# A change to a kernel

A Trainium2 kernel in raw Bass. Each change is traced through the code before it is run; then its result is given, and at the end why.

## The inputs

From the reference program:

~~~python
kernel_name = 'mk_gnn_preln_d4_gnn_r16_dd09b7'
~~~

The reference program's inputs, by name, type and shape:

~~~text
x: float32 [6250, 128]
src: int32 [106250]
dst: int32 [106250]
edge_type_500: int32 [106250]
L0_gnn_rel_emb: float32 [500, 128]
L0_gnn_W_neighbor: float32 [128, 128]
L0_gnn_loop_weight: float32 [128, 128]
L1_gnn_W_in: float32 [128, 256]
L1_gnn_b_in: float32 [256]
L1_gnn_router_W: float32 [3, 512, 8]
L1_gnn_router_b: float32 [3, 8]
L1_gnn_weak_W: float32 [3, 4, 256, 256]
L1_gnn_weak_b: float32 [3, 4, 256]
L1_gnn_strong_W1: float32 [3, 4, 256, 512]
L1_gnn_strong_b1: float32 [3, 4, 512]
L1_gnn_strong_W2: float32 [3, 4, 512, 256]
L1_gnn_strong_b2: float32 [3, 4, 256]
L1_gnn_conf_W: float32 [3, 256, 1]
L1_gnn_conf_b: float32 [3, 1]
L1_gnn_W_out: float32 [256, 128]
L1_gnn_b_out: float32 [128]
L2_gnn_W1: float32 [128, 128]
L2_gnn_b1: float32 [128]
L2_gnn_W2: float32 [128, 1]
L2_gnn_b2: float32 [1]
L2_gnn_W4: float32 [128, 128]
L2_gnn_b4: float32 [128]
L3_gnn_Wl: float32 [3, 128, 128]
L3_gnn_bl: float32 [3, 128]
L3_gnn_Wr: float32 [3, 128, 128]
~~~

## The kernel

This version passes the check below. Parts that the changes do not touch are left out, as marked.

~~~python
import concourse.bass as bass
from concourse import mybir
from contextlib import ExitStack, contextmanager
N = 6250
E = 106250
D = 128
H = 256
RELS = 500
NE = 8
NW = 4
P = 128
GROUP = 4
WIN = 64
RING = 16
# ... lines 15 to 21 stand in the diff
GCOLS = SETS * P
NB = -(-N // P) + 1
SPARE_BLOCK = NB - 1
NPAD = NB * P
SPARE = SPARE_BLOCK * P
# ... lines 27 to 29 left out
BIASES = 2 * NW * H
NODE_BLOCKS = NB - 1
TINY = 16
TINY_BLOCKS = NODE_BLOCKS * P // TINY
LANES = 3
FINE = 32
CHUNKS = 7
BLOCKS_PER_CHUNK = NODE_BLOCKS // CHUNKS
HALF_COLS = BLOCKS_PER_CHUNK * P // 2
BATCH = 7
# ... lines 40 to 42 left out
LANE_TARGETS = ((0, 11), (3, 16), (10, 16))
# ... lines 44 to 51 left out
B16 = mybir.dt.bfloat16
PARTS = 3
YH = 2 * D
# ... lines 55 to 59 left out
AX = mybir.AxisListType
@contextmanager
def phase(nc, bank, *names, pool_dmas=()):
    assert len(names) <= len(bank), len(names)
# ... lines 64 to 70 left out
def turns(eng, first, end):
    yield from range(first, end)
class Chain:
    def __init__(self, eng, sem):
        self.eng, self.sem, self.n = eng, sem, 0
# ... lines 76 to 79 left out
class Results:
    def __init__(self, sem, names):
        self.sem, self.names = sem, names.split()
        assert len(set(self.names)) == len(self.names)
    def at(self, name, i):
# ... lines 85 to 87 left out
class Maker:
    def __init__(self, eng, mine, i):
        self.eng, self.mine, self.i, self.next = eng, mine, i, 0
# ... lines 91 to 96 left out
    def need(self, results, name):
        self.eng.wait_ge(results.sem, results.at(name, self.i))
# ... lines 99 to 101 left out
        self.eng.nop(nofuse=True)
def gnn_kernel(nc, t, out):
    ctx = ExitStack()
    with ctx:
# ... lines 106 to 110 left out
        gathered = [ctx.enter_context(nc.semaphore(f"gathered{k}")) for k in range(RING)]
        for some in (bank, gathered):
# ... lines 113 to 121 left out
        rows256 = [dram(f"rows256_{k}", [NPAD, H]) for k in range(2)]
        parts128 = [dram(f"parts128_{k}", [NPAD, PARTS * D], B16) for k in range(2)]
        parts256 = [dram(f"parts256_{k}", [NPAD, PARTS * H], B16) for k in range(2)]
        rows_yh = dram("rows_yh", [NPAD, YH])
        parts_yb = dram("parts_yb", [NPAD, PARTS * D], B16)
# ... lines 127 to 152 left out
        zeros = sb("zeros", [P, P])
# ... lines 154 to 157 left out
        far = sb("far", [1, 3], I32)
# ... lines 159 to 162 left out
        def setup():
            with ExitStack() as tmp:
                ip = tmp.enter_context(psum("setup_ps", [P, 8, 512]))
                stage = acc[:, :, :].rearrange("p a n -> p (a n)")
                at = [0]
                def part(n, rows=P):
                    at[0] += n
                    return stage[0:rows, at[0] - n:at[0]]
# ... lines 171 to 176 left out
                basef = part(GCOLS, 1)
                minr = part(STEPS, 1)
# ... lines 179 to 190 left out
                with phase(nc, bank, "zeroed", "loaded", "filled", "pool_own", "consts", "own_s", "masked",
# ... lines 192 to 224 left out
                    def _(pool):
# ... lines 226 to 228 left out
                        nc.gpsimd.memset(zeros[:, :], 0.0)
# ... lines 230 to 235 left out
                        nc.gpsimd.iota(stepr, pattern=[[1, STEPS]], base=0, channel_multiplier=0,
# ... lines 237 to 252 left out
                    def _(dve):
# ... lines 254 to 259 left out
                        own(nc.vector.tensor_reduce(least, v, AX.X, ALU.min))
                        own(nc.vector.tensor_reduce(most, v, AX.X, ALU.max))
                        own(nc.vector.tensor_tensor(v, v, least.unsqueeze(2).to_broadcast([P, SETS, ROW]), ALU.subtract))
                        own(nc.vector.tensor_tensor(most, most, least, ALU.subtract))
                        own(nc.vector.tensor_reduce(span, most, AX.X, ALU.max))
                        dve.wait_ge(transposed, 1)
                        nc.vector.tensor_copy(wini, ip[0:SETS, 6, 0:P]).then_inc(spilled, 1)
                        for k, dst in ((0, src_idx), (1, rel), (2, types)):
                            for a in range(SETS):
                                own(nc.vector.tensor_copy(
                                    dst[:, a * ROW:(a + 1) * ROW].rearrange("p (g q) -> p q g", q=GROUP),
                                    ip[:, SETS * k + a, :].rearrange("p (q g) -> p q g", q=GROUP)))
                        own(nc.vector.tensor_reduce(morer, ip[0:1, 7, 0:P], AX.X, ALU.max))
                        own(nc.vector.tensor_copy(spani, morer))
                        own(nc.vector.tensor_scalar(more[0:1, 0:1], spani, WIN.bit_length() - 1, None,
                                                    ALU.logical_shift_right))
                        own(nc.vector.tensor_copy(mayber, more[0:1, 0:1]))
# ... lines 277 to 284 stand in the diff
                        own(nc.vector.tensor_reduce(lastr, touch, AX.X, ALU.max))
                        own(nc.vector.tensor_tensor(lastr, lastr, br, ALU.subtract))
                        own(nc.vector.tensor_tensor_scan(timer, lastr, lastr, 0.0, ALU.max, ALU.max))
                        own(nc.vector.tensor_tensor(timer, timer, br, ALU.add))
                        own(nc.vector.tensor_scalar(mayber, mayber, float(2 * STEPS), 1.0, ALU.mult, ALU.add))
                        own(nc.vector.tensor_scalar(timer, timer, mayber, None, ALU.add))
                        own(nc.vector.tensor_tensor(hit, timer.unsqueeze(1).to_broadcast([1, STEPS, NB]),
                                                    stepr.unsqueeze(2).to_broadcast([1, STEPS, NB]), ALU.is_equal))
                        own(nc.vector.tensor_reduce(tailr, hit.rearrange("o s b -> o (s b)"), AX.X, ALU.add))
                        own(nc.vector.tensor_copy(tail_start[0:1, :], tailr))
                        own(nc.vector.tensor_scalar(br, br, float(-SPARE_BLOCK), None, ALU.add))
                        own(nc.vector.tensor_tensor(hit, hit, br.unsqueeze(1).to_broadcast([1, STEPS, NB]), ALU.mult))
                        own(nc.vector.tensor_reduce(blockr, hit, AX.X, ALU.add))
                        nc.vector.tensor_scalar(step_block[0:1, :], blockr, float(SPARE_BLOCK), None, ALU.add)
# ... lines 299 to 311 left out
        def first_norm():
            with ExitStack() as tmp:
# ... lines 314 to 321 left out
                with phase(nc, bank, "own_s", "var_s", "root", "scaled", "h_done", "first", "second", "left", "third",
                           "stored") as (block, sems):
                    own_s, var_s, root, scaled, h_done, first, second, left, third, stored = sems
                    @block.vector
                    def _(dve):
# ... lines 327 to 343 left out
                        for q in range(parts):
                            some = slice(q * per, (q + 1) * per)
                            dve.wait_ge(first, q + 1)
                            nc.vector.tensor_tensor(r_nodes[:, some, :], h_nodes[:, some, :], cut[:, some, 0, :],
                                                    ALU.subtract).then_inc(left, 1)
                            dve.wait_ge(second, q + 1)
                            nc.vector.tensor_tensor(cut[:, some, 2, :], r_nodes[:, some, :], cut[:, some, 1, :],
                                                    ALU.subtract).then_inc(third, 1)
                    @block.scalar
                    def _(act):
# ... lines 354 to 356 left out
                        for q in range(parts):
                            with act.Fori(q * per, (q + 1) * per) as b:
                                one = bass.ds(b, 1)
                                nc.scalar.activation(h_nodes[:, one, :].rearrange("p b d -> p (b d)"),
                                                     x_nodes[:, one, :].rearrange("p b d -> p (b d)"),
                                                     ACT.Relu, bias=shift[:, one], scale=rstd[:, one]).then_inc(h_done, 1)
                            some = slice(q * per, (q + 1) * per)
                            act.wait_ge(h_done, per * (q + 1))
                            nc.scalar.copy(cut[:, some, 0, :], h_nodes[:, some, :]).then_inc(first, 1)
                            act.wait_ge(left, q + 1)
                            nc.scalar.copy(cut[:, some, 1, :], r_nodes[:, some, :]).then_inc(second, 1)
                    @block.sync
                    def _(sp):
                        for q in range(parts):
                            some = slice(q * per, (q + 1) * per)
                            nodes = slice(q * per * P, (q + 1) * per * P)
                            sp.wait_ge(h_done, per * (q + 1))
                            sp.dma_start(rows128[0][nodes, :].rearrange("(b p) d -> p b d", p=P),
                                         h_nodes[:, some, :]).then_inc(stored, 16)
                            sp.wait_ge(third, q + 1)
                            sp.dma_start(parts128[0][nodes, :].rearrange("(b p) d -> p b d", p=P),
                                         cut[:, some, :, :].rearrange("p b c d -> p b (c d)")).then_inc(stored, 16)
                        sp.wait_ge(stored, 32 * parts)
# ... lines 380 to 394 left out
        def next_round():
            with phase(nc, bank, "none") as (block, _sems):
                @block.vector
                def _(dve):
                    nc.vector.tensor_scalar(iota_row[:, :], iota_row[:, :], float(WIN), None, ALU.add)
                    nc.vector.tensor_scalar(iota_col[:, :], iota_col[:, :], float(WIN), None, ALU.add)
                    nc.vector.tensor_scalar(win[0:1, :], win[0:1, :], WIN, SPARE, ALU.add, ALU.min)
        def edge_pass(table, width, work, edge_net=None, prologue=None):
            first_round()
            n_sums = 2
            rounds = nc.values_load(more[0:1, 0:1], min_val=0, max_val=NPAD // WIN) + 1
            with ExitStack() as tmp:
                ring = tmp.enter_context(sbuf("ring", [P, RING, YH], FP) if edge_net
                                         else sbuf("ring", [P, RING, PARTS * width], B16))
                onehot = tmp.enter_context(sbuf("onehot", [P, 2, HALF, WIN], FP if edge_net else B16))
                idx = tmp.enter_context(sbuf("idx", [P, 2, HALF], I32))
                sums = tmp.enter_context(psum("sums", [P, 2, 512]))
                bufs = work.buffers(tmp)
# ... lines 413 to 415 left out
                if edge_net:
                    (w2, b2) = edge_net
                    onehot_t = tmp.enter_context(sbuf("onehot_t", [WIN, 2, HALF * P], B16))
                    relb = tmp.enter_context(sbuf("relb", [WIN, 2, HALF * P]))
                    ywin = tmp.enter_context(sbuf("ywin", [WIN, GROUPS, PARTS * D], B16))
# ... lines 421 to 425 left out
                    names += ["rel_loaded0", "rel_loaded1", "z_done", "net_own", "dot_done", "weight_done",
                              "weighted"] + [f"ywin_loaded{g}" for g in range(GROUPS)]
                def programs(block, sems, loop):
                    sem = dict(zip(names, sems))
                    tiles_done, added, finished = sem["tiles_done"], sem["added"], sem["finished"]
# ... lines 431 to 442 stand in the diff
                        def when_due(load):
                            return load if work.LATE and eng is not nc.sync else load()
                        def block_at(i):
                            return eng.value_load(step_block[0:1, bass.ds(i, 1)], min_val=0, max_val=SPARE_BLOCK)
                        if loop == "edges":
# ... lines 448 to 468 stand in the diff
                            work.credits(eng)
                            with eng.Fori(0, LAST + 1 - start) as i:
                                b = nc.s_assert_within(start + i, 0, LAST, skip_runtime_bounds_check_because="i ends at LAST")
                                for _ in work.part(eng, i, when_due(lambda: b), None):
                                    pass
                                if work.LATE:
                                    for _ in work.late_part(eng, i, b):
                                        pass
                    BANKS_FREE = 2
                    @block.gpsimd
# ... lines 479 to 485 stand in the diff
                                    pool.wait_ge(idx_ready, i * 2 + (h + 1))
                                pool.wait_ge(tiles_done, i * RING + (k + 1))
                                pool.nop(nofuse=True)
                                nc.gpsimd.indirect_dma_start(
                                    ring[:, k, :], None, table,
# ... lines 491 to 493 left out
                    def _(act):
# ... lines 495 to 497 left out
                        def load_targets(i, h):
                            act.dma_start(relb[:, h, :].rearrange("p (g j) -> p g j", j=ROW),
                                          rel_rows[bass.ds(i * GROUPS + h * 2, 2), :].unsqueeze(0).to_broadcast((WIN, 2, ROW))
                                          ).then_inc(sem[f"rel_loaded{h}"], 16)
                        def load_window(i, g):
                            w = act.value_load(win[0:1, bass.ds(i * GROUPS + g, 1)], min_val=0, max_val=SPARE)
                            act.wait_ge(tiles_done, i * RING + GROUP * (g + 1))
                            act.dma_start(ywin[:, g, :], parts_yb[bass.ds(w, WIN), :]).then_inc(sem[f"ywin_loaded{g}"], 16)
# ... lines 506 to 508 left out
                        def tile(i, k):
                            g, q = divmod(k, GROUP)
                            if k % HALF == stage_at:
# ... lines 512 to 514 left out
                                stage(i, k // HALF, (i + 1) * RING + k // HALF * HALF)
                            if edge_net and q == 0:
                                if g % 2 == 0:
                                    load_rel(i + 1, g // 2)
                                load_window(i + (g + 2) // GROUPS, (g + 2) % GROUPS)
                                act.wait_ge(sem["dot_done"], i * GROUPS + (g + 1))
# ... lines 521 to 524 left out
                                stage(0, h, h * HALF)
                            if edge_net:
                                for k in range(2):
                                    load_targets(0, k)
                                    load_window(0, k)
# ... lines 530 to 537 stand in the diff
                            prologue(sp, sem["small_loaded"], sem["large_loaded"], sem["down_loaded"])
                        over(sp, lambda i, k: None)
                    @block.vector
                    def _(dve):
                        def one_hots(i, h):
                            dve.wait_ge(tiles_done, i * RING + HALF * (h + 1))
                            cols = rel[:, bass.ds(i * RING + h * HALF, HALF)].unsqueeze(2).to_broadcast([P, HALF, WIN])
                            places = iota_row[:, :].unsqueeze(1).to_broadcast([P, HALF, WIN])
                            if edge_net:
                                dve.wait_ge(sem[f"rel_loaded{h}"], i * 16 + 16)
# ... lines 548 to 550 left out
                        def dots(i, g):
                            n = i * (2 * GROUPS) + 2 * g
                            k = g * GROUP
                            dve.wait_ge(sem["z_done"], i * GROUPS + (g + 1))
# ... lines 555 to 562 left out
                            nc.vector.tensor_reduce(dot[:, g % 2, :], hidden[:, :, :], AX.X,
                                                    ALU.add).then_inc(sem["dot_done"], 1)
                        def tile(i, k, ahead=True):
                            g, q = divmod(k, GROUP)
                            if edge_net and q == 0:
                                dve.wait_ge(sem["weight_done"], i * GROUPS + (g + 1))
                                dve.wait_ge(tiles_done, i * RING + GROUP * (g + 3))
# ... lines 570 to 577 left out
                            if edge_net and (ahead or g < GROUPS - 1):
                                dots(i + (g + 1) // GROUPS, (g + 1) % GROUPS)
                            w = dve.value_load(win[0:1, bass.ds(i * GROUPS + g, 1)], min_val=0, max_val=SPARE)
                            dve.wait_ge(tiles_done, i * RING + (GROUP * (g + 1) + RING))
                            dve.wait_ge(added, i * GROUPS + (g + 2))
# ... lines 583 to 600 left out
                    def _(pe):
                        def tile_sum(ap, lhs, rhs, first, last=False):
                            return nc.tensor.matmul(ap, lhs, rhs, start=first, stop=last, skip_group_check=True)
                        def hidden_net(i, k):
# ... lines 605 to 608 left out
                            if q == 0:
                                pe.wait_ge(sem[f"ywin_loaded{g}"], i * 16 + 16)
# ... lines 611 to 615 left out
                        def net_tile(i, k, ahead=True):
# ... lines 617 to 623 left out
                            pe.wait_ge(added, i * GROUPS + (g + 1))
                            pe.wait_ge(sem["weighted"], i * GROUPS + (g + 1))
# ... lines 626 to 630 left out
                        def tile(i, k):
# ... lines 632 to 634 left out
                            if q == 0:
                                pe.wait_ge(added, i * GROUPS + (g + 1))
# ... lines 637 to 649 left out
                        if loop == "edges":
                            pe.sem_inc(tiles_done, RING)
# ... lines 652 to 664 left out
        class Work:
# ... lines 666 to 689 left out
            def part(self, eng, i, b, added):
                for e, f in ((nc.tensor, self.on_pe), (nc.scalar, self.on_act), (nc.vector, self.on_dve), (nc.sync, self.on_sp)):
                    if e is eng:
                        if not self.LATE:
                            eng.wait_ge(self.sem["finished"], i + 1)
                        yield from f(eng, Maker(eng, self.results(eng)[0], i), i, b, added)
# ... lines 696 to 703 left out
            def loads(self, m, pairs):
                m.apart()
                for dst, src in pairs:
                    m.eng.dma_start(dst, src).then_inc(self.sem["block_in"], 16)
# ... lines 708 to 713 left out
            def stored(self, m, stores):
                m.apart()
                for dst, src in stores:
                    m.eng.dma_start(dst, src).then_inc(self.sem["block_out"], 16)
# ... lines 718 to 745 left out
        def rows_of(table, b, lo=0, hi=None):
            return table[bass.ds(b * P, P), lo:(hi or table.shape[1])]
        class Layer0(Work):
# ... lines 749 to 791 left out
            def on_dve(self, dve, m, i, b, added):
# ... lines 793 to 818 left out
                m.done("next_row", nc.vector.tensor_tensor(s["row"][:, :], p["pc"][:, 0:H], self.b_in, ALU.add), wait=True)
# ... lines 820 to 839 left out
        class Layer1(Work):
# ... lines 841 to 1042 left out
            def late_pe(self, pe, m, i, b, routed):
# ... lines 1044 to 1054 left out
                if routed:
                    pe.wait_ge(self.dve.sem, self.dve.at("logits_sb", i + 1))
# ... lines 1057 to 1222 left out
                def part(name, shape, dt=FP):
                    return tmp.enter_context(sbuf(name, shape, dt))
# ... lines 1225 to 1311 left out
        def cols_of(b):
            at = b % BLOCKS_PER_CHUNK * P
            return slice(at, at + P)
        def first_layer(block_base, column_of, places, begin, embp, wn, wl, w_in, b_in):
# ... lines 1316 to 1324 left out
            with ExitStack() as tmp:
                def part(name, shape, dt=FP):
                    return tmp.enter_context(sbuf(name, shape, dt))
# ... lines 1328 to 1334 left out
                far_f, bad = part("far_f", [1, 3]), part("bad", [1, 1])
# ... lines 1336 to 1339 left out
                spare = acc[:, :, :].rearrange("p a n -> p (a n)")[:, words:]
# ... lines 1341 to 1352 left out
                with phase(nc, bank, *names) as (block, sems):
# ... lines 1354 to 1371 left out
                    def _(sp):
                        def load_edges(b):
                            if b >= HELD:
                                sp.wait_ge(hot_done, BATCH * (b - HELD + 1))
                            for n in range(BATCH):
                                at = sp.value_load(begin[0:1, b * BATCH + n:b * BATCH + n + 1], min_val=0,
                                                   max_val=TCOLS * P - LANES * P)
                                sp.dma_start(held[:, b % HELD, n, :, :], codes[bass.ds(at, LANES * P), :]
                                             .rearrange("(j p) c -> p j c", p=P)).then_inc(sem[f"edges{b % HELD}"], 16)
                        def load_rows(h):
                            bs = blocks_of(h)
                            nodes = slice(bs[0] * P, (bs[-1] + 1) * P)
                            if h:
                                sp.wait_ge(by_pe.sem, by_pe.at("h2_t", h - 1))
                            sp.dma_start(h_in[:, 0:len(bs), :],
                                         rows128[0][nodes, :].rearrange("(b p) d -> p b d", p=P)).then_inc(sem["h_loaded"], 16)
                            if h:
                                sp.wait_ge(by_act.sem, by_act.at("h_row", h - 1))
# ... lines 1390 to 1392 left out
                        def store(h):
# ... lines 1394 to 1397 left out
                            sp.wait_ge(by_dve.sem, by_dve.at("rdeg_row", h))
                            sp.dma_start(rdeg_dram[:, h * HALF_COLS:(h + 1) * HALF_COLS], rdeg[:, :]).then_inc(rows_out, 16)
                            yield 9
                            sp.wait_ge(by_dve.sem, by_dve.at("new_x", h))
                            sp.dma_start(x_rows[nodes, :].rearrange("(b p) d -> p b d", p=P), x[:, 0:nb, :]).then_inc(rows_out, 16)
                            yield 19
                            sp.wait_ge(by_dve.sem, by_dve.at("row", h))
# ... lines 1405 to 1407 left out
                            sp.wait_ge(by_dve.sem, by_dve.at("cut2", h))
# ... lines 1409 to 1425 left out
                    def _(dve):
# ... lines 1427 to 1447 left out
                        def layer(h):
# ... lines 1449 to 1452 left out
                            at = h % 2 * HALF_COLS
# ... lines 1454 to 1462 left out
                            m.done("rdeg_row1", nc.vector.tensor_scalar(rdeg[:, :], deg[:, at:at + HALF_COLS], 1.0, None, ALU.max),
# ... lines 1464 to 1497 left out
                            for ps, lo in ((even_ps, 0), (odd_ps, 2)):
                                some = min(2, nb - lo)
                                ins = nc.vector.tensor_tensor(row[:, lo:lo + some, :],
                                                              ps[:, 0:some * H].rearrange("p (b d) -> p b d", d=H),
                                                              b_in.unsqueeze(1).to_broadcast([P, some, H]), ALU.add)
# ... lines 1503 to 1522 left out
                        nc.vector.tensor_reduce(total[:, :], tally[:, :], AX.X, ALU.add).then_inc(sem["summed"], 1)
                        dve.wait_ge(sem["totalled"], 1)
                        own = Chain(dve, sem["own_s"])
                        own(nc.vector.tensor_scalar(counts_hold[:, :], deg_ps[:, 0:1], float(E), None, ALU.is_equal))
# ... lines 1527 to 1533 stand in the diff
                    @block.tensor
                    def _(pe):
                        def sum_of(ap, lhs, rhs, first, last):
                            return nc.tensor.matmul(ap, lhs, rhs, start=first, stop=last, skip_group_check=True)
                        def window(w):
# ... lines 1539 to 1542 left out
                            def counts(j, lo, hi, first=False, last=False):
                                at = cut_at[j] - LANE_TARGETS[j][0] * NODE_BLOCKS
                                to = lo // (TINY // 2) * 512 + lo % (TINY // 2) * NODE_BLOCKS
                                return sum_of(counts_ps[:, k, to:to + (hi - lo) * NODE_BLOCKS],
                                              hot[:, k, j, 0:2, :].rearrange("p s c -> p (s c)"),
                                              hot_col[:, k, at + lo * NODE_BLOCKS:at + hi * NODE_BLOCKS], first, last)
# ... lines 1549 to 1557 left out
                        def product(h, i):
                            s = h % 2
                            if i < NODE_BLOCKS * PARTS:
                                b, c = divmod(i, PARTS)
                                return sum_of(agg_ps[:, 0:HALF_COLS], parts_in[:, b, c, :], sheets[s][:, b, :], i == 0, False)
                            i -= NODE_BLOCKS * PARTS
                            if i < REL_BLOCKS * PARTS:
                                m, c = divmod(i, PARTS)
# ... lines 1566 to 1607 left out
                        for g in range(halves + 2):
# ... lines 1609 to 1611 left out
                            for n in range(windows):
# ... lines 1613 to 1617 left out
                                if done == 0:
                                    pe.wait_ge(evicted, windows * (h + 1))
                                    if h:
                                        pe.wait_ge(by_act.sem, by_act.at("sums_in", h - 1))
                                upto = products * (n + 1 - PRODUCTS_FROM) // (windows - PRODUCTS_FROM)
                                if upto > products - REL_BLOCKS and h:
                                    pe.wait_ge(by_dve.sem, by_dve.at("deg1", h - 1))
# ... lines 1625 to 1632 left out
                    def _(act):
# ... lines 1634 to 1653 left out
                        def layer(h):
# ... lines 1655 to 1657 left out
                            at = h % 2 * HALF_COLS
# ... lines 1659 to 1662 left out
                            nc.scalar.copy(agg[:, at:at + HALF_COLS], agg_ps[:, 0:HALF_COLS])
                            m.done("sums_in", nc.scalar.copy(deg[:, at:at + HALF_COLS], deg_ps[:, 0:HALF_COLS]))
# ... lines 1665 to 1700 left out
        def far_sums(table, tmp, relations=None):
            ring = tmp.enter_context(sbuf("far_ring", [P, GROUP, PARTS * D], B16))
            hot = tmp.enter_context(sbuf("far_hot", [P, GROUP, WIN], B16))
            idx = tmp.enter_context(sbuf("far_idx", [P, 2, GROUP], I32))
            if relations is not None:
                rel_ring = tmp.enter_context(sbuf("far_rel", [P, GROUP, PARTS * D], B16))
                ones16 = tmp.enter_context(sbuf("far_ones", [P, P], B16))
            two = 1 if relations is None else 2
            with ExitStack() as own:
# ... lines 1710 to 1719 left out
                    @block.gpsimd
                    def _(pool):
                        nc.gpsimd.memset(acc[:, 0, :], 0.0)
                rounds = nc.values_load(far[0:1, 0:1], min_val=1, max_val=NPAD // WIN + 1)
                with nc.Fori(0, rounds):
# ... lines 1725 to 1731 stand in the diff
                            with act.Fori(0, steps(act)) as i:
                                act.wait_ge(added, i + 1)
                                act.nop(nofuse=True)
                                if relations is not None:
                                    nc.scalar.copy(idx[:, 1, :], types[:, bass.ds(i * GROUP, GROUP)])
                                nc.scalar.copy(idx[:, 0, :], src_idx[:, bass.ds(i * GROUP, GROUP)]).then_inc(idx_ready, 1)
                        @block.gpsimd
                        def _(pool):
                            with pool.Fori(0, steps(pool)) as i:
                                pool.wait_ge(idx_ready, i + 1)
                                for k in range(GROUP):
                                    pool.nop(nofuse=True)
                                    nc.gpsimd.indirect_dma_start(
                                        ring[:, k, :], None, table,
# ... lines 1746 to 1754 left out
                        def _(dve):
                            with dve.Fori(0, steps(dve)) as i:
# ... lines 1757 to 1760 left out
                                w = dve.value_load(win[0:1, bass.ds(i, 1)], min_val=0, max_val=SPARE)
# ... lines 1762 to 1784 left out
        def blocks_again(work):
            with ExitStack() as tmp:
                bufs = work.buffers(tmp)
                names = ["added", "finished", "block_in", "block_out", "pe_result", "act_result", "dve_result"]
                with phase(nc, bank, *names) as (block, sems):
                    work.bind(dict(zip(names, sems)), bufs, False)
                    def over(eng):
                        start = eng.value_load(far[0:1, 2:3], min_val=0, max_val=SPARE_BLOCK)
                        work.credits(eng)
                        with eng.Fori(0, SPARE_BLOCK + 1 - start) as i:
                            b = nc.s_assert_within(start + i, 0, SPARE_BLOCK,
                                                   skip_runtime_bounds_check_because="i ends at SPARE_BLOCK")
# ... lines 1797 to 1810 left out
        def dense_pass(l, w3, bufs):
# ... lines 1812 to 1822 left out
            with ExitStack() as tmp:
                ps = tmp.enter_context(psum("agg_ps", [P, 2, 512]))
                xt_ps, xw_ps, aw_ps, sq_ps = (tmp.enter_context(psum(n, [P, 512])) for n in ("xt_ps", "xw_ps", "aw_ps", "sq_ps"))
                with phase(nc, bank, *names) as (block, sems):
                    sem = dict(zip(names, sems))
                    @block.sync
                    def _(sp):
                        for k in range(UNITS):
                            some = slice(k * per, (k + 1) * per)
# ... lines 1832 to 1898 left out
                    def _(act):
                        for g in range(halves + 1):
                            h = g - 1
                            if g:
                                at = h % 2 * HALF_COLS
# ... lines 1904 to 1919 left out
                            if g:
# ... lines 1921 to 1924 left out
                                if last_layer:
                                    act.dma_start(out[nodes, :].rearrange("(b p) d -> p b d", p=P),
                                                  bufs["result"][:, h % 2, 0:len(bs), :]).then_inc(sem[f"stored{h % 2}"], 16)
                                else:
                                    act.dma_start(parts128[(l + 1) % 2][nodes, :].rearrange("(b p) d -> p b d", p=P),
                                                  nxt[:, bs[0]:bs[-1] + 1, :, :].rearrange("p b c d -> p b (c d)")
                                                  ).then_inc(sem[f"stored{h % 2}"], 16)
                        for k in range(2):
                            act.wait_ge(sem[f"stored{k}"], 8 * halves)
                    @block.vector
                    def _(dve):
                        own = Chain(dve, sem["own_s"])
                        for g in range(halves + 1):
                            h = g - 1
                            if g:
# ... lines 1940 to 1954 left out
                                for j in range(nb):
                                    step = nc.vector.scalar_tensor_tensor(out=r[:, j, :], in0=xw_ps[:, j * D:(j + 1) * D],
                                                                          scalar=m[:, 4 + j:5 + j], in1=w3[:, 2, :],
                                                                          op0=ALU.mult, op1=ALU.add)
                                step.then_inc(sem["xw_read"], 1)
                                dve.wait_ge(sem["xw_read"], h + 1)
                                for j in range(nb):
                                    step = nc.vector.scalar_tensor_tensor(out=u[:, j, :], in0=aw_ps[:, j * D:(j + 1) * D],
                                                                          scalar=m[:, j:j + 1], in1=r[:, j, :], op0=ALU.mult,
                                                                          op1=ALU.add)
                                step.then_inc(sem["aw_read"], 1)
                                dve.wait_ge(sem["aw_read"], h + 1)
                                if last_layer:
                                    for k in {b // per for b in bs}:
                                        dve.wait_ge(sem[f"x{k}"], 16)
                                    if h >= 2:
                                        dve.wait_ge(sem[f"stored{p}"], 16 * (h // 2))
# ... lines 1972 to 1981 left out
                            if g < halves:
                                at = g % 2 * HALF_COLS
                                node = g * HALF_COLS
                                dve.wait_ge(sem["multiplied"], UNITS * (g + 1))
                                nc.vector.scalar_tensor_tensor(out=agg[:, at:at + HALF_COLS], in0=ps[:, g % 2, 0:HALF_COLS],
                                                               scalar=counts_hold[:, :], in1=acc[:, 0, node:node + HALF_COLS],
                                                               op0=ALU.mult, op1=ALU.add).then_inc(sem["agg_in"], 1)
        def dense_layers(lay, w3):
            flat = big[:, :, :].rearrange("p a n -> p (a n)")
            words = NODE_BLOCKS * PARTS * D // 2
            parts = [flat[:, k * words:(k + 1) * words].bitcast(B16).rearrange("p (b c d) -> p b c d", c=PARTS, d=D)
# ... lines 1993 to 2005 left out
            for k, n in enumerate(("r", "u", "left")):
                at = 2 * words + k * 4 * D
                bufs[n] = flat[:, at:at + 4 * D].rearrange("p (b d) -> p b d", d=D)
            with phase(nc, bank, "stored") as (block, (stored,)):
# ... lines 2010 to 2013 left out
                def _(sp):
                    sp.dma_start(parts128[1][SPARE:NPAD, :], parts128[0][SPARE:NPAD, :]).then_inc(stored, 16)
                    sp.wait_ge(stored, 16)
# ... lines 2017 to 2020 left out
        def load(pairs):
            with phase(nc, bank, "loaded") as (block, (loaded,)):
                @block.sync
                def _(sp):
                    for dst, src in pairs:
                        sp.dma_start(dst, src).then_inc(loaded, 16)
                    sp.wait_ge(loaded, 16 * len(pairs))
        def relation_parts(wn, wl, w_in, b_in, embp):
            whole = (REL_BLOCKS - 1) * P
            with ExitStack() as tmp:
                emb, left = (tmp.enter_context(sbuf(n, [P, REL_BLOCKS, D])) for n in ("emb", "left"))
                with phase(nc, bank, "zeroed", "loaded", "own_s", "stored") as (block, (zeroed, loaded, own_s, stored)):
# ... lines 2033 to 2036 left out
                    def _(sp):
                        pairs = [(emb[:, 0:REL_BLOCKS - 1, :], t["L0_gnn_rel_emb"][0:whole, :].rearrange("(m p) d -> p m d", p=P)),
                                 (wn[:, :], t["L0_gnn_W_neighbor"]), (wl[:, :], t["L0_gnn_loop_weight"]),
                                 (w_in[:, :], t["L1_gnn_W_in"]), (b_in[:, :], bcast_vec(t["L1_gnn_b_in"]))]
                        for dst, src in pairs:
                            sp.dma_start(dst, src).then_inc(loaded, 16)
                        sp.wait_ge(zeroed, 1)
                        sp.dma_start(emb[0:RELS - whole, REL_BLOCKS - 1, :], t["L0_gnn_rel_emb"][whole:RELS, :]).then_inc(loaded, 16)
                        sp.wait_ge(own_s, 4)
                        sp.dma_start(emb_rows.rearrange("(m p) d -> p m d", p=P),
                                     embp[:, :, :, :].rearrange("p m c d -> p m (c d)")).then_inc(stored, 16)
                        sp.wait_ge(stored, 16)
                    @block.vector
                    def _(dve):
                        own = Chain(dve, own_s)
                        dve.wait_ge(loaded, 16 * 6)
                        own(nc.vector.tensor_copy(embp[:, :, 0, :], emb[:, :, :]))
                        own(nc.vector.tensor_tensor(left[:, :, :], emb[:, :, :], embp[:, :, 0, :], ALU.subtract))
                        own(nc.vector.tensor_copy(embp[:, :, 1, :], left[:, :, :]))
                        own(nc.vector.tensor_tensor(embp[:, :, 2, :], left[:, :, :], embp[:, :, 1, :], ALU.subtract))
        def expert_tables(lay):
            w = {
# ... lines 2059 to 2064 left out
                "bias": lay.enter_context(sbuf("bias", [PARTS, BIASES], B16)),
                "ones3": lay.enter_context(sbuf("ones3", [PARTS, P], B16)),
# ... lines 2067 to 2069 left out
            with ExitStack() as tmp:
                raw, left = (tmp.enter_context(sbuf(n, [P, 3, cols])) for n in ("raw", "left"))
                cut = tmp.enter_context(sbuf("cut", [P, 3, PARTS, cols], B16))
# ... lines 2073 to 2099 left out
        def load_experts(l, w):
            def prologue(sp, small, large, down):
                count = {small: 0, large: 0, down: 0}
                def go(dst, src, sem=small):
                    sp.dma_start(dst, src).then_inc(sem, 16)
# ... lines 2105 to 2114 left out
                for k in range(2):
                    rows = slice(k * P, (k + 1) * P)
# ... lines 2117 to 2210 left out
~~~

## The check

Each version is built for the chip and then run in the instruction-level simulator with its race detector on. The run must end, and the outputs must be finite and agree with the reference within bounds. A version can fail by a data race, a semaphore race, a deadlock, NaN or inf, wrong values, a read of memory that it has not written, or a refusal by the build. The simulator fills memory that was never written with NaN and refuses most reads of bytes that still belong to an earlier tile.

## Change 1, to the kernel above

~~~diff
--- before.py
+++ after.py
@@ -15,7 +15,13 @@
 HALF = RING // 2
 GROUPS = RING // GROUP
 TILES = -(-E // P)
-STEPS = -(-TILES // RING)
+TURNS = -(-TILES // RING)
+PERIOD = (4, 4, 4, 5)
+PERIODS = 11
+STEP_GROUPS = (6,) + PERIOD * PERIODS + (4, 4, 4, 3)
+STEPS = len(STEP_GROUPS)
+FIRST_GROUP = [sum(STEP_GROUPS[:i]) for i in range(STEPS + 1)]
+assert FIRST_GROUP[STEPS] == TURNS * GROUPS
 ROW = GROUP * P
 SETS = -(-E // (ROW * P))
 TCOLS = SETS * P * GROUP
@@ -277,8 +283,15 @@
                         dve.wait_ge(moved, 32)
                         dve.wait_ge(consts, 1)
                         own(nc.vector.tensor_copy(basef, win_base[0:1, :]))
-                        own(nc.vector.tensor_reduce(minr, basef[:, 0:STEPS * GROUPS].rearrange("o (s g) -> o s g", g=GROUPS),
-                                                    AX.X, ALU.min))
+                        span_of = FIRST_GROUP[1 + len(PERIOD)] - FIRST_GROUP[1]
+                        steps_of = slice(1, 1 + len(PERIOD) * PERIODS)
+                        for r in range(len(PERIOD)):
+                            some = basef[:, FIRST_GROUP[1]:FIRST_GROUP[steps_of.stop]].rearrange("o (a g) -> o a g", g=span_of)
+                            at = FIRST_GROUP[1 + r] - FIRST_GROUP[1]
+                            own(nc.vector.tensor_reduce(minr[:, steps_of].rearrange("o (a r) -> o a r", r=len(PERIOD))[:, :, r],
+                                                        some[:, :, at:at + PERIOD[r]], AX.X, ALU.min))
+                        for i in (0, *range(steps_of.stop, STEPS)):
+                            own(nc.vector.tensor_reduce(minr[:, i:i + 1], basef[:, FIRST_GROUP[i]:FIRST_GROUP[i + 1]], AX.X, ALU.min))
                         own(nc.vector.tensor_tensor(touch, minr.unsqueeze(1).to_broadcast([1, NB, STEPS]),
                                                     endr.unsqueeze(2).to_broadcast([1, NB, STEPS]), ALU.is_le))
                         own(nc.vector.tensor_tensor(touch, touch, stepr.unsqueeze(1).to_broadcast([1, NB, STEPS]), ALU.mult))
@@ -431,12 +444,14 @@
                     idx_ready, onehot_ready = sem["idx_ready"], sem["onehot_ready"]
                     work.bind(sem, bufs, loop == "edges")
                     def over(eng, per_tile, per_tile_last=None):
-                        def step(i, works, per_tile=per_tile):
+                        def step(i, works):
                             due = [[w, 0] for w in works]
-                            for k in range(RING):
-                                per_tile(i, k)
+                            first, n = FIRST_GROUP[i] * GROUP, STEP_GROUPS[i] * GROUP
+                            for j in range(n):
+                                turn, k = divmod(first + j, RING)
+                                (per_tile_last if per_tile_last and turn == TURNS - 1 else per_tile)(turn, k)
                                 for one in due:
-                                    while one[1] <= k:
+                                    while one[1] < (j + 1) * RING // n:
                                         one[1] = next(one[0], RING)
                             for w, _ in due:
                                 assert next(w, None) is None, "all of a block's work has its place in the step"
@@ -448,21 +463,17 @@
                             work.credits(eng)
                             step(0, [])
                             if work.LATE:
-                                step(1, [work.part(eng, 0, when_due(lambda: block_at(1)), GROUPS + BANKS_FREE)])
+                                step(1, [work.part(eng, 0, when_due(lambda: block_at(1)), FIRST_GROUP[1] + BANKS_FREE)])
                                 for i in turns(eng, 2, STEPS):
                                     works = [work.late_part(eng, i - 2, block_at(i - 1) if eng is nc.sync else None, routed=True),
-                                             work.part(eng, i - 1, when_due(lambda: block_at(i)), i * GROUPS + BANKS_FREE)]
+                                             work.part(eng, i - 1, when_due(lambda: block_at(i)), FIRST_GROUP[i] + BANKS_FREE)]
                                     step(i, works[::-1] if eng is nc.sync else works)
                                 for _ in work.late_part(eng, STEPS - 2, block_at(STEPS - 1) if eng is nc.sync else None):
                                     pass
                             else:
-                                def full_step(i, per_tile):
+                                for i in turns(eng, 1, STEPS):
                                     b = None if eng is nc.tensor else when_due(lambda: block_at(i))
-                                    step(i, [work.part(eng, i - 1, b, i * GROUPS + BANKS_FREE)], per_tile)
-                                for i in turns(eng, 1, STEPS - (1 if per_tile_last else 0)):
-                                    full_step(i, per_tile)
-                                if per_tile_last:
-                                    full_step(STEPS - 1, per_tile_last)
+                                    step(i, [work.part(eng, i - 1, b, FIRST_GROUP[i] + BANKS_FREE)])
                             work.leave(eng, STEPS - 1)
                         else:
                             start = eng.value_load(tail_start[0:1, 0:1], min_val=0, max_val=LAST)
@@ -479,7 +490,7 @@
                     def _(pool):
                         if loop != "edges":
                             return
-                        for i in turns(pool, 0, STEPS):
+                        for i in turns(pool, 0, TURNS):
                             for k in range(RING):
                                 h, c = divmod(k, HALF)
                                 if c == 0:
@@ -530,8 +541,8 @@
                         over(act, tile)
                         if edge_net and loop == "edges":
                             for k in range(2):
-                                act.wait_ge(sem[f"rel_loaded{k}"], STEPS * 16 + 16)
-                                act.wait_ge(sem[f"ywin_loaded{k}"], STEPS * 16 + 16)
+                                act.wait_ge(sem[f"rel_loaded{k}"], TURNS * 16 + 16)
+                                act.wait_ge(sem[f"ywin_loaded{k}"], TURNS * 16 + 16)
                     @block.sync
                     def _(sp):
                         if prologue and loop == "edges":
@@ -1527,7 +1538,7 @@
                         own(nc.vector.tensor_scalar(far_off[:, :], counts_hold[:, :], FAR, None, ALU.mult))
                         own(nc.vector.tensor_scalar(bad[:, :], counts_hold[0:1, :], -1.0, 1.0, ALU.mult, ALU.add))
                         own(nc.vector.tensor_copy(far_f[:, 0:1], more[0:1, 0:1]))
-                        own(nc.vector.memset(far_f[:, 1:2], float(STEPS * GROUPS - 1)))
+                        own(nc.vector.memset(far_f[:, 1:2], float(TURNS * GROUPS - 1)))
                         own(nc.vector.tensor_scalar(far_f[:, 0:2], far_f[:, 0:2], bad[:, :], 1.0, ALU.mult, ALU.add))
                         own(nc.vector.tensor_scalar(far_f[:, 2:3], counts_hold[0:1, :], float(SPARE_BLOCK), None, ALU.mult))
                         own(nc.vector.tensor_copy(far[0:1, :], far_f[:, :]))
@@ -1725,7 +1736,7 @@
                     with phase(nc, bank, "idx_ready", "hot_ready", "summed", "added", pool_dmas=gathered) as (block, sems):
                         idx_ready, hot_ready, summed, added = sems
                         def steps(eng):
-                            return eng.value_load(far[0:1, 1:2], min_val=1, max_val=STEPS * GROUPS)
+                            return eng.value_load(far[0:1, 1:2], min_val=1, max_val=TURNS * GROUPS)
                         @block.scalar
                         def _(act):
                             act.sem_inc(added, 1)
~~~

### Trace

1. The hunks in order.
(a) Constants: `TURNS` takes the old value of `STEPS`; `STEP_GROUPS`, `FIRST_GROUP` and a smaller `STEPS` are new.
(b) Setup: one reduce into `minr` becomes several, on VectorE, in the `own` chain.
(c) `step` walks a variable number of tiles and picks `per_tile_last` by turn.
(d) The calls of `work.part` pass `FIRST_GROUP[i] + BANKS_FREE` as the value for `added`, and `full_step` goes.
(e) The gather loop on pool runs over `TURNS`.
(f) The final waits on `rel_loaded` and `ywin_loaded` use `TURNS`.
(g) The far constants use `TURNS * GROUPS`.

2. Constants. TILES = ceil(106250/128) = 831, and TURNS = ceil(831/16) = 52. The groups are 6 + 11*17 + 4+4+4+3 = 6 + 187 + 15 = 208 = 52*4, so the assert holds. STEPS = 1 + 44 + 4 = 49. FIRST_GROUP begins 0, 6, 10, 14, 18, 23; FIRST_GROUP[45] = 193, [48] = 205, [49] = 208.

3. Setup reduces. `span_of` = 23 - 6 = 17 and `steps_of` = 1..44. `some` is basef columns 6..192, 187 = 11*17, so the split is exact. For r = 0..3, `at` = 0, 4, 8, 12 with widths 4, 4, 4, 5; the last ends at 17. The output is `minr[:, 1:45]` viewed as (11, 4), column r: shape [1, 11] against an input of [1, 11, w] reduced over X.
Middle check: a = 5, r = 3 is step 1+20+3 = 24. It reads groups 6+85+12 = 103 to 107, and FIRST_GROUP[24] = 6 + 5*17 + 12 = 103. These agree.
The loop over `(0, 45, 46, 47, 48)` fills the remaining columns. Is any column of `minr` left unwritten? 0, 1..44 and 45..48 cover all 49. basef has GCOLS = 2*128 = 256 columns, enough for 208, and is written whole by the `tensor_copy` before. The operands are strided views along the free dimension on one partition, which VectorE accepts. The Trainium skill's VectorE page warns that a same-engine read after a write needs a semaphore; every one of these goes through `own`, as the old one did.

4. Does the schedule stay correct with uneven steps? `touch` marks step s for block b if minr[s] <= endr[b]; `lastr` is the largest such step. The scan makes timer strictly increasing in b, plus 1. Block b is finished at step timer, and the part called there waits `FIRST_GROUP[i] + BANKS_FREE`, which is the two initial credits plus all groups of steps 0..i-1. For i = 1 that is 8: groups 0..5 added. For i = 48 it is 207: groups 0..204 added. Groups of step i and later have a base above the block's end, so their windows do not touch it. The data dependence is therefore kept.
A node has about 17 edges and a block about 2176, or 4.25 groups, so step 0 with 6 groups usually covers block 0. Where it does not, timer grows and the block goes to a later step or the tail.

5. Can a block be lost with 49 steps for 50 blocks? `tail_start` counts the hits. Block 48 has lastr 48, hence timer 49, no hit; block 49 gets at least 50. With 0..47 hit, tail_start = 48, and the tail loop runs from it to LAST. With `more` = 1, mayber = 98 + 1 = 99, above step 48, so nothing hits and all blocks are in the tail. The definition of LAST is left out.

6. The walk in `step`. Step 0: first = 0, n = 24: turn 0 k 0..15, turn 1 k 0..7. Step 1: first = 24, turn 1 k 8..15 then turn 2 k 0..7. Step 48: first = 205*4 = 820, n = 12: 820 = 51*16 + 4, so turn 51 k 4..15. The whole walk covers 832 tiles once, which is what the pool loop over TURNS gathers. Turns on ScalarE, TensorE and VectorE keep their old (turn, k) arguments, so `added`, `tiles_done`, `idx_ready` and the ring indices keep their values.

7. `per_tile_last` now applies where turn == 51, which covers the end of step 47 too (FIRST_GROUP[47] = 201, so turns 50 and 51). Does this remove anything from the earlier groups? The printed VectorE test is `ahead or g < GROUPS - 1`, so only group 3 differs. In the LATE branch the old code never used it; the calls of `over` for VectorE and TensorE are left out, so whether a LATE pass hands one in is not visible.

8. Progress. For n = 16 the test `one[1] < j + 1` equals the old `one[1] <= k`. For n = 20 the bound is 0 at j = 0 and 16 at j = 19; for n = 24 step 0 has no works. For n = 12 the bounds are 1, 2, 4, 5, 6, 8, ..., 16. All end at 16, so the generators are exhausted as before and the assert holds.

9. The n = 12 bound jumps by two. Can that deadlock two interleaved works? In the LATE branch, step 48 runs `late_part(46, routed=True)` before `part(47)` at each tile, on all but sync. Positions 2 and 3 now run as late 2, late 3, part 2, part 3. Late TensorE work waits `self.dve.at("logits_sb", i + 1)`, produced by VectorE for the part in the same step. If that wait sat in the odd position of a pair and the part's feeding matmul in the same pair, TensorE would wait for itself. The positions in `late_pe` and the part are left out, so no printed line shows it. Only pairs (2,3), (6,7), (10,11), (14,15) are exposed. All steps of 16 and 20 tiles advance by at most one position, keeping the old order among works.

10. Other deadlock: does a part wait for adds not yet issued? VectorE adds group g inside its tile call after `tiles_done` for that group, and the step boundary is always at a group boundary (multiples of 4 tiles). So adds of earlier steps stand before the part on its queue; TensorE issues those tiles before its part too. The lookahead in `tile` waits only on earlier tiles.

11. Lambdas: `when_due(lambda: block_at(i))` in a loop is consumed within `step(i, ...)` of the same trip, or loaded at once when not LATE, so the late binding of `i` does no harm. `block_at` reads step_block columns 1..48 of 49, all written.

12. Pool and closing waits. ScalarE loads turn i+1 ahead through turn 52; the waits 52*16+16 = 848 equal 53 loads of 16, as before. Far: 207 + 1 = 208 with `max_val` 208, unchanged in value.

13. Weighing. The sums, indices and waits agree. The riskiest new access is the read of acc by the part at a boundary inside a turn; `FIRST_GROUP[i] + BANKS_FREE` closes it. The remaining doubt is a deadlock in the three-group last step of the LATE pass, with hidden positions, and a use of `STEPS` in an unseen line. The forecast is a pass.

Verdict before the run: it passes the check (chance of passing: 77 in 100).

### Result

The version produced NaN or inf.

~~~text
NonfiniteError: parts_yb has 9600 nan elements, 39.0625%
~~~

## Trying a fix

The message says 9600 elements of a `parts_yb` read are NaN: 39.0625% of 24576 = WIN * PARTS * D, so 25 rows of one 64-row window. The last group's 266 edges, at 17 per node, place its window near 6233; 6233 + 39 = 6272 = `SPARE`, so its last 25 rows lie in the spare block. Only unhit steps carry `SPARE_BLOCK` in `step_block`; the tail likely ends at block 48. Formerly 51 working steps against at most 48 hits always left spares. Change 1's `STEP_GROUPS` gives STEPS = 49: blocks 0..47 hit all steps 1..48, and nobody writes the spare rows. One repair is one more working step than hits. A longer schedule supplies it through the existing path, whereas extending the tail would touch hidden counts.

~~~diff
--- before.py
+++ after.py
@@ -18,6 +18,6 @@
 TURNS = -(-TILES // RING)
 PERIOD = (4, 4, 4, 5)
-PERIODS = 11
-STEP_GROUPS = (6,) + PERIOD * PERIODS + (4, 4, 4, 3)
+PERIODS = 7
+STEP_GROUPS = (6,) + PERIOD * PERIODS + (4,) * 20 + (3,)
 STEPS = len(STEP_GROUPS)
 FIRST_GROUP = [sum(STEP_GROUPS[:i]) for i in range(STEPS + 1)]
~~~

The groups sum to 6 + 119 + 80 + 3 = 208 and STEPS becomes 50. Block 48 is touched by the last step and stays in the tail, so at most 48 hits meet 49 working steps and one step must process the spare block in every pass. The setup views still divide: 119 = 7 * 17 and 28 = 7 * 4. The last step keeps twelve tiles, so its paired positions remain a deadlock risk, as does any hidden use of the step count. Chance of passing: 84 in 100.

The patched version passed the check.

The run confirms that one more working step restores the writer of the spare rows; the patched version was not run on a chip. It cures the fault, giving up one saved step and 16 of the 44 steps in the `PERIOD` pattern. That the tail ends at block 48, and that extending it "would touch hidden counts", were guesses at left-out lines. The stores into `parts_yb` are left out too, so that an idle step writes its spare rows is inferred from the message and from the run that passed. No printed assert ties `STEPS` to `NODE_BLOCKS`; `assert STEPS - 1 >= NODE_BLOCKS`, placed after the line `NODE_BLOCKS = NB - 1`, would guard it.

## Why change 1 failed

The deciding rule comes from the simulator: a load from a float table in DRAM must not bring in rows that nothing has written, even where no edge needs them. Before the change these rows had a writer because there were more parts than hits. No printed line requires that a step of the edge pass be left over for the spare block.

On a chip, finite leftovers in these rows would likely be multiplied by zero, since no edge targets them, while NaN or inf leftovers would spoil sums; not run.

The trace in hindsight. Step 5 stopped short, though what it states is true. It asked "Can a block be lost with 49 steps for 50 blocks?" and counted "0..47 hit, tail_start = 48" without noticing that 48 hits fill all 48 parts. It did not ask what an idle step does. The printed `float(SPARE_BLOCK)` added to `blockr` answers that, and `max_val=SPARE` on `win`, with 64 rows per load, shows that windows may reach into those rows.

Step 11 checked that `step_block` is written, not which values it takes. Step 13 named the read of `acc` as the riskiest access; it was the `parts_yb` window, which no step followed.

Step 10 is too broad where it says that the lookahead in `tile` "waits only on earlier tiles": the printed `dots` waits on `z_done` for the next group. This played no part in the failure.

The deadlock feared in steps 9 and 13 did not appear: the patched version still ends with a step of three groups, now step 49, and finished in the simulator.

To carry over. When a change removes surplus loop steps, list what the idle steps wrote by default, here the spare block, and check that every row which a padded window can read still has a writer.
